# A change to a kernel

A Trainium2 kernel in raw Bass. Each change is traced through the code before it is run; then its result is given, and at the end why.

## The inputs

The reference program's inputs, by name, type and shape:

~~~text
x: float32 [12500, 256]
src: int32 [200000]
dst: int32 [200000]
edge_weight: float32 [200000]
L0_gnn_W1: float32 [256, 256]
L0_gnn_b1: float32 [256]
L0_gnn_W2: float32 [256, 256]
L0_gnn_b2: float32 [256]
L0_ffn_router_w: float32 [8, 256]
L0_ffn_w1: float32 [8, 256, 256]
L0_ffn_b1: float32 [8, 256]
L0_ffn_w2: float32 [8, 256, 256]
L0_ffn_b2: float32 [8, 256]
~~~

## The kernel

This version passes the check below. Parts that the changes do not touch are left out, as marked.

~~~python
from contextlib import ExitStack
import concourse.bass as bass
from concourse import mybir
F32 = mybir.dt.float32
I32 = mybir.dt.int32
U32 = mybir.dt.uint32
ALU = mybir.AluOpType
ACT = mybir.ActivationFunctionType
AX = mybir.AxisListType
P = 128
N, D, NEDGE, NEXP = 12500, 256, 200000, 8
KD = D // P
NB = -(-N // P)
NP = NB * P
LAST = N - (NB - 1) * P
GE = 512
GT = GE // P
R = 4
MR = 4
NI = 98
NG = NI * R
NT = NG * GT
LO, HI = 16, 6
W = LO * HI
GQ = 98
GC = NG // GQ
FULLC = NEDGE // (GQ * GE)
REST = NEDGE - FULLC * GQ * GE
RESTQ, RESTE = REST // GE, REST % GE
PAD = P
DUMMY = PAD + NP
ACCW = DUMMY + P
DTOP, DNONE = NB + 1, NB
EPS = 1e-5
TINY = 1.2e-38
CH = 24
DT = 2
XS = 7
YS = 14
SG = 8
QG = 4
ST = SG * GT
NS = NG // SG
SB = 10
LOW = (W - LO) // LO
OC = NP // LO + LOW
OH = -(-OC // 2)
DENSE = (39,16,12)
PH = len(DENSE)
GD = sum(DENSE)
ND = GD * GT
FIRST = [sum(DENSE[:p]) for p in range(PH + 1)]
WT = 4
DW = 128
PIECES = 2
HB = NB // PIECES
KW = WT * HB
HOT = 4
TB = 3
AHEAD = 2
FINAL = 1
SHORT = R * (NI - 1) + FINAL - (NG - GD)
PER = [R - 1] * SHORT + [R] * (NI - 1 - SHORT) + [FINAL]
CUM = [sum(PER[:i]) for i in range(NI + 1)]
NG1 = CUM[NI]
NS1 = 98
NSL = max(NS1, NI)
TILES = 3
BLOCKS = 4
GAP = 3
EARLY, AT_SLOT = 2, 87
NG2 = NG1
PER2 = PER
CUM2 = [sum(PER2[:i]) for i in range(NI + 1)]
ORDER2 = [*range(NB - 1, NB - 1 - AT_SLOT, -1), *range(EARLY - 1, -1, -1), *range(NB - 1 - AT_SLOT, EARLY - 1, -1)]
WIN, ROOM, RING = 64, 128, 192
CAP = 4096
RE = CAP + P
FILL, FILLS = 4, NEXP * RE // P // 4
BEHIND, KEEP = 10, 16
VISITS = [[(0, 1, 2), (3, 4, 5), (6, 7)][k % 3] for k in range(NI - 2)] + [(0, 1, 2, 3), tuple(range(NEXP))]
TILES2 = [e for v in VISITS for e in v]
TAT = [sum(len(v) for v in VISITS[:k]) for k in range(NI + 1)]
def done_by(c):
    two = [[n for n, x in enumerate(TILES2) if n >= TAT[c - 1] and x == e][0:2][-1] for e in range(NEXP)]
    return max(two)
assert RING == ROOM + WIN and FILLS * FILL * P == NEXP * RE and FILLS < NI and CUM2[NI] == NG2 and len(VISITS) == NI and BEHIND + 2 < KEEP
assert all(v == tuple(range(v[0], v[0] + len(v))) for v in VISITS)
assert NG1 == NG - GD and 0 < SHORT < NI - 2 and KW <= 512 and NS1 >= NI and GD <= GQ and PIECES * HB == NB and TILES <= HOT
assert NB % 2 == 0 and NG * GE >= NEDGE and FULLC == GC - 1 and R * GT == 16 and NI == NB == YS * (NI // YS) == 2 * NS and NB // XS == YS and NG == NS * SG == GQ * QG and QG == GC
def dense_places():
    tiles, tile_at, block_at, sum_at, n = [], [], [], [], R
    for p, groups in enumerate(DENSE):
        for c in range(PIECES):
            tiles += [(p, c, t) for t in range(FIRST[p] * GT, FIRST[p + 1] * GT)]
            tile_at += [n + t // TILES for t in range(groups * GT)]
            n = tile_at[-1] + 1
            block_at += [n + b // BLOCKS for b in range(HB)]
            n = block_at[-1] + 1
            sum_at.append(n)
            n += GAP
    return tiles, tile_at, block_at, sum_at
TILE, TILE_AT, BLOCK_AT, SUM_AT = dense_places()
CHUNKS = -(-HB // BLOCKS)
QUAD_AT = [BLOCK_AT[c * HB + b] for c in range(PH * PIECES) for b in range(0, HB, BLOCKS)]
QUADS = len(QUAD_AT)
BLOCKS1 = PH * PIECES * HB
PASSES = -(-PH // 2)
STEPS2 = PASSES * NB
STEP2_AT = [R + j * (CUM[AT_SLOT - 3] - 2 * R) // STEPS2 for j in range(STEPS2)]
SUM2_AT = [STEP2_AT[(q + 1) * NB - 1] + 1 for q in range(PASSES)]
assert SUM2_AT[-1] < CUM[AT_SLOT - 1]
assert SUM_AT[-1] < CUM[AT_SLOT + 1]
def build(nc, x, src, dst, ew, gw1, gb1, gw2, gb2, rw, ew1, eb1, ew2, eb2, out):
    ctx = ExitStack()
    def sb(name, shape, dt=F32):
        return ctx.enter_context(nc.sbuf_tensor(name, shape, dt))
    def pb(name):
        return ctx.enter_context(nc.psum_tensor(name, [P, 512], F32))
    def sem(name):
        return ctx.enter_context(nc.semaphore(name))
    ytab = [nc.dram_tensor(f"ytab{l}", [NP + l * P, D], F32).ap() for l in range(2)]
    gtab = nc.dram_tensor("gtab", [4, NG], F32).ap()
    dtab = nc.dram_tensor("dtab", [2, P], F32).ap()
    ptab = nc.dram_tensor("ptab", [1, 1], F32).ap()
    amat = nc.dram_tensor("amat", [PASSES, NB, P, 2 * DW], F32).ap()
    ytile = nc.dram_tensor("ytile", [NEXP * RE, D], F32).ap()
    accbuf = sb("accbuf", [P, KD * ACCW])
    accT = accbuf[:, :].rearrange("p (k n) -> p k n", k=KD)
    first_edge = accT[:, 0, 0:PAD]
    valid = accbuf[0:1, PAD + NP:PAD + NP + 2 * P][:, 0:2 * NSL].rearrange("o (l s) -> o l s", l=2)
    small = accbuf[0:1, KD * ACCW - P:KD * ACCW]
    old = sb("old", [P, 19 * D])
    new = sb("new", [P, 16 * D])
    resb = old[:, 11 * D:13 * D]
    past = resb[:, 0:ND]
    out_of = sb("out_of", [P, 2])
    worst = sb("worst", [1, 1])
    wbuf = sb("wbuf", [P, 2 * NEXP * KD * D])
    GW = GC * GE
    def edges_at(n):
        return wbuf[0:GQ, n * GW:(n + 1) * GW].rearrange("q (c e) -> q c e", c=GC)
    dst_f, src_f, ew_g, rel_g = (edges_at(n) for n in range(4))
    dst_i, src_i = dst_f.bitcast(I32), src_f.bitcast(I32)
    at = [0]
    def behind(words, parts=P):
        v = wbuf[0:parts, at[0]:at[0] + words]
        at[0] += words
        return v
    win = behind(QG * HI * GQ, QG * LO).rearrange("l (c s) -> l c s", s=GQ)
    ohbuf = behind(GC * OC)
    onehot = ohbuf.rearrange("q (c n) -> q c n", c=GC)
    cols = ohbuf[0:W, 0:OC]
    assert at[0] <= 3 * GW
    at[0] = 3 * GW
    winT = behind(GC * W, GQ)
    degT = behind(P, NB)
    mean2, dif, sq = behind(NB), behind(NB), behind(NB)
    lnscale, lnbias, lnsc_f, lnbi_f = behind(NB), behind(NB), dif, sq
    zeros = behind(3 * W)
    assert at[0] <= 4 * GW and GC * OC <= GC * 2 * OH
    mat = wbuf[:, 0:DW * HB]
    mat_nodes = mat.rearrange("p (h d) -> p h d", d=DW)
    at[0] = DW * HB
    key_s = [behind(KW) for u in range(HOT)]
    low_s = [behind(P) for u in range(HOT)]
    iota_k = behind(KW)
    assert at[0] <= 4 * GW
    w1_s = wbuf[:, 0:NEXP * KD * D].rearrange("p (e k n) -> p e k n", e=NEXP, k=KD)
    w2_s = wbuf[:, NEXP * KD * D:].rearrange("p (e k n) -> p e k n", e=NEXP, k=KD)
    work = old[:, 0:11 * D]
    at2 = [0]
    def tile(words):
        v = work[:, at2[0]:at2[0] + words]
        at2[0] += words
        return v
    x2, tok, free, lin = tile(D), tile(D), tile(D), tile(D)
    tokS = [tile(KD * P).rearrange("p (k n) -> p k n", k=KD) for u in range(2)]
    front = [tile(D) for u in range(2)]
    hS = tile(2 * KD * P).rearrange("p (u k n) -> p u k n", u=2, k=KD)
    aggS = tile(KD * P).rearrange("p (k n) -> p k n", k=KD)
    assert at2[0] == 11 * D
    hS2 = work[:, 8 * D:10 * D]
    low_t, key_t = work[:, 5 * D:5 * D + ND], [work[:, 8 * D - ND:8 * D], past]
    assert 2 * ND <= 3 * D
    at2[0] = 0
    def row(words):
        return tile(words)[0:1, :]
    rows = row(4 * NG).rearrange("o (t g) -> o t g", t=4)
    one = row(1)
    xcum = row(NG + 1)
    taken = row(2 * (NSL + 1)).rearrange("o (l s) -> o l s", l=2)
    slotf = row(5 * NSL).rearrange("o (t s) -> o t s", t=5)
    plain = row(1)
    assert at2[0] <= 11 * D
    srcT = sb("srcT", [P, NT], I32)
    relT = sb("relT", [P, NT])
    ewT = sb("ewT", [P, NT])
    msg = sb("msg", [P, MR * GT, D])
    sel = sb("sel", [P, R * GT, W])
    msgw = msg[:, :, :].rearrange("p c n -> p (c n)")
    loT, hiT, dstT = msgw[:, 0:NT], msgw[:, NT:2 * NT], new[:, 3 * D:3 * D + NT]
    NH = NB // 2
    stats = msgw[:, 2 * NT:2 * NT + NH * 6].rearrange("p (b t) -> p b t", t=6)
    minus_mean, square_sum = (msgw[:, 2 * NT + (6 + n) * NH:2 * NT + (7 + n) * NH] for n in range(2))
    lo_i, hi_i = loT.bitcast(I32), hiT.bitcast(I32)
    y1 = msg[:, 0:YS, :]
    selw = sel[:, :, :].rearrange("p c w -> p (c w)")
    onelo = selw[:, 0:2 * DT * P].rearrange("p (h k n) -> p h k n", h=2, k=DT)
    onehi = selw[:, 2 * DT * P:2 * DT * (P + NB)].rearrange("p (h k n) -> p h k n", h=2, k=DT)
    wlo = selw[:, 0:2 * ST * LO].rearrange("p (h k n) -> p h k n", h=2, k=ST)
    whi = selw[:, 2 * ST * LO:2 * ST * (LO + HI)].rearrange("p (h k n) -> p h k n", h=2, k=ST)
    xidx = sb("xidx", [P, GT], I32)
    xrel = sb("xrel", [P, GT])
    ident = sb("ident", [P, P])
    iota = sb("iota", [P, 2 * P])
    gmin = sb("gmin", [GQ, GC])
    gmax = sb("gmax", [GQ, GC])
    ints = sb("ints", [GQ, GC], I32)
    gbase = sb("gbase", [GQ, GC])
    gextra = sb("gextra", [GQ, GC])
    gcol = sb("gcol", [GQ, GC])
    tbase = sb("tbase", [1, NG], I32)
    textra = sb("textra", [1, NG + 1], I32)
    tgeneral = sb("tgeneral", [1, 1], I32)
    tgeneral2 = sb("tgeneral2", [1, 1], I32)
    tslot = sb("tslot", [1, 2, NSL], I32)
    tmat = sb("tmat", [1, ND], I32)
    tcol = sb("tcol", [1, PH], I32)
    is_plain = sb("is_plain", [P, 1])
    dinv = sb("dinv", [P, NB + 2])
    gw = [old[:, (13 + 2 * l) * D:(15 + 2 * l) * D].rearrange("p (k n) -> p k n", k=KD) for l in range(2)]
    gb = [old[:, 17 * D:18 * D], sb("gb1", [P, D])]
    rwT = sb("rwT", [P, KD, NEXP])
    b1_s = sb("b1_s", [P, NEXP, KD])
    b2_last = sb("b2_last", [P, 2 * D])
    b2_s = [*(old[:, (12 + e) * D:(13 + e) * D] for e in range(4)), *(new[:, (1 + e) * D:(2 + e) * D] for e in range(2)),
            *(b2_last[:, e * D:(e + 1) * D] for e in range(2))]
    xS = [sb(f"xS{u}", [P, D]) for u in range(2)]
    yS = xS
    unread = [t.rearrange("p (k n) -> p k n", k=KD) for t in (xS[1][:, :], b2_s[-1][:, :])]
    ring = old[:, 0:12 * D].rearrange("p (e k c) -> p e k c", e=NEXP, k=KD)
    agg2 = old[:, 16 * D:17 * D].rearrange("p (k n) -> p k n", k=KD)
    tok2, place2 = old[:, 17 * D:18 * D], old[:, 18 * D:19 * D]
    tokS2 = agg2
    before, ones = new[:, 0:P], new[:, P:2 * P]
    hidS = [new[:, (3 + u) * D:(4 + u) * D].rearrange("p (k n) -> p k n", k=KD) for u in range(2)]
    ysb = [new[:, (5 + u) * D:(6 + u) * D] for u in range(2)]
    got = [[new[:, (7 + 2 * u + c) * D:(8 + 2 * u + c) * D] for c in range(2)] for u in range(2)]
    x22 = new[:, 11 * D:12 * D]
    rows_in = [new[:, (3 + u * BLOCKS) * D:(3 + (u + 1) * BLOCKS) * D].rearrange("p (r n) -> p r n", r=BLOCKS) for u in range(TB)]
    rows2 = [new[:, (12 + u) * D:(13 + u) * D] for u in range(2)]
    mats2 = [new[:, (14 + u) * D:(15 + u) * D] for u in range(2)]
    TOT, STARTS, RANK, BASE, CNT = (slice(8 * n, 8 * n + 8) for n in range(5))
    state = sb("state", [P, 64])
    eq = sb("eq", [P, 2, 2, NEXP])
    oo = sb("oo", [P, 2, NEXP])
    spot = sb("spot", [P, 2, NEXP])
    pairs = sb("pairs", [P, 2, 2, NEXP])
    loc = sb("loc", [P, 4])
    gidx = sb("gidx", [P, KEEP, 2], U32)
    wts2 = sb("wts2", [P, KEEP, 2])
    nbias = sb("nbias", [P, 1])
    var3 = sb("var3", [P, 3])
    scale3 = sb("scale3", [P, 3])
    limits = sb("limits", [1, 2, NEXP])
    most = sb("most", [1, 2, NEXP])
    bad = sb("bad", [1, 5])
    tint = sb("tint", [1, 2, 3 * NEXP], I32)
    h1, h1T = tok, tokS[0]
    res = [new[:, (7 + u) * D:(8 + u) * D] for u in range(2)]
# ... lines 272 to 290 left out
    psD = ctx.enter_context(nc.psum_tensor("psD", [P, 1024], F32))[:, :].rearrange("p (k n) -> p k n", k=KD)
# ... lines 292 to 299 left out
    def sums_of(l, n):
        return wide[n % len(wide)] if l == 0 else part[n % 2]
# ... lines 302 to 306 left out
    def hold(eng):
        eng.sem_inc(held[eng], 1)
# ... lines 309 to 363 left out
    s_mat = sem("s_mat")
    s_rowsin = [sem(f"s_rowsin{r}") for r in range(TB)]
    s_block = sem("s_block")
    s_dense = sem("s_dense")
# ... lines 368 to 373 left out
    s_added = sem("s_added")
# ... lines 375 to 431 left out
    def words(eng, ap, n, low, high, why="they were worked out of node numbers below N, within these bounds"):
        _, v = nc.values_load_multi_w_load_instructions(ap, engines=[eng.engine], min_val=low, max_val=high,
                                                        skip_runtime_bounds_check_because=why)
        return v[0:n]
    def general(eng):
        return words(eng, tgeneral[0:1, 0:1], 1, 0, 1)[0]
    def general2(eng):
        return words(eng, tgeneral2[0:1, 0:1], 1, 0, 1)[0]
    def bases_at(eng, group, n):
        return words(eng, tbase[0:1, group:group + n], n, PAD - (W - LO), DUMMY - LO)
    C1, E1, C2, E2, ROW = range(5)
    def slot_word(eng, t, k):
        low, high = {C1: (PAD, DUMMY), E1: (0, NB + 1)}[t]
        return words(eng, tslot[0:1, t, k - 1:k], 1, low, high)[0]
    class Slot:
        def __init__(self, k, u, pair=None, col=None, entry=None, row=None):
            self.k, self.u, self.pair = k, u, (k + u) // 2 if pair is None else pair
            self.col, self.entry, self.row = col, entry, row
    def late(eng, l, body):
        def places(n):
            if isinstance(n, int) and n == 0 and l == 1:
                return dict(col=PAD + N - P, entry=DTOP, row=N - P)
            c = n * -P + (NB - 1) * P
            return dict(col=c + PAD, entry=n * -1 + (NB - 1), row=c)
        slots = (NS1, NI)[l]
        for n in range(2):
            body(Slot(slots + 1 + n, (slots + 1 + n) % 2, **places(n)))
        with eng.Fori(1, NB // 2) as j:
            for u in range(2):
                body(Slot(j * 2 + (slots + 1 + u), (slots + 1 + u) % 2, pair=j + (slots // 2 + 1), **places(j * 2 + u)))
    def wait(eng, s, count):
        if not isinstance(count, int):
            eng.wait_ge(s, count)
        elif count > 0:
            eng.wait_ge(s, count)
    def parts_of(q):
        return min(2, PH - 2 * q)
    def landed2(j):
        r = j % 2
        return 16 * (len(range(r, QUADS, TB)) + 2 * (j // 2 + 1))
    def quad_of(j):
        return j // HB * CHUNKS + j % HB // BLOCKS
    def blocks_of(u):
        return min(BLOCKS, HB - u % CHUNKS * BLOCKS)
    def blocks_through(u):
        return u // CHUNKS * HB + min(HB, (u % CHUNKS + 1) * BLOCKS)
    def uses(k):
        return (k + 1) // 2
    def stored(eng, n):
        wait(eng, m_ystore[0], 16 * ((n + 1) // 2))
        wait(eng, m_ystore[1], 16 * (n // 2))
    def node_rows(k):
        b = ORDER2[k - 1]
        return b, P if b < NB - 1 else LAST
    def stand(eng, slot):
        if not isinstance(slot.k, int):
            hold(eng)
    NTR = 4 * GC
    def xblock(b, n=P):
        return accT[0:n, :, PAD + b * P:PAD + (b + 1) * P]
    turns = [(a, c) for c in range(GC) for a in range(2)] + [(a, c) for a in (2, 3) for c in range(GC)]
    @block.sync
    def _(sp):
# ... lines 495 to 507 left out
        def further(l):
            with sp.Fori(0, NG) as g:
                sp.wait_ge(s_xfree[l], g + 1)
                hold(sp)
                sp.dma_start(xidx[:, :], srcT[:, bass.ds(g * GT, GT)]).then_inc(s_xidx[l], 16)
        def store_y2(s):
            sp.wait_ge(s_y2, s.k)
            wait(sp, s_y2out, s.k * 16 - 16)
            stand(sp, s)
            sp.dma_start(ytab[1][bass.ds(s.col - PAD, P), :], yS[s.u][:, :]).then_inc(s_y2out, 16)
        def load_x2(s):
            wait(sp, s_x2, s.k - 2)
            stand(sp, s)
            sp.dma_start(xS[s.u][:, :], x[bass.ds(s.row, P), :]).then_inc(s_xl[s.u], 16)
        def store_out(s):
            sp.wait_ge(s_yadd, s.k * NEXP)
            wait(sp, s_out, s.k * 16 - 16)
            stand(sp, s)
            sp.dma_start(out[bass.ds(s.row, P), :], res[s.u][:, :]).then_inc(s_out, 16)
        def both(s):
            load_x2(s)
            store_out(s)
        def load_rows(u):
            b, n = u // CHUNKS % PIECES * HB + u % CHUNKS * BLOCKS, blocks_of(u)
            if u >= TB:
                sp.wait_ge(s_block, blocks_through(u - TB))
            sp.dma_start(rows_in[u % TB][:, 0:n, :], ytab[0][b * P:(b + n) * P, :].rearrange("(r p) d -> p r d", p=P))\
                .then_inc(s_rowsin[u % TB], 16)
        def store_mat(u):
            p, c, b, n = u // (PIECES * CHUNKS), u // CHUNKS % PIECES, u % CHUNKS * BLOCKS, blocks_of(u)
            if b == 0:
                sp.wait_ge(s_mat, sum(place <= QUAD_AT[u] for place in TILE_AT))
            to = amat[p // 2, c * HB + b:c * HB + b + n, :, p % 2 * DW:(p % 2 + 1) * DW].rearrange("b p d -> p b d")
            sp.dma_start(to, mat_nodes[:, b:b + n, :]).then_inc(s_matout, 16)
# ... lines 542 to 569 left out
        def load_x(k):
            b, n = node_rows(k)
            wait(sp, s_x2, k - 2)
            sp.dma_start(xS[k % 2][0:n, :], x[b * P:b * P + n, :]).then_inc(s_xl[k % 2], 16)
        def store_tile(n, k):
            e, u = TILES2[n], n % 2
            if n == TAT[k - 1]:
                sp.wait_ge(m_ints, k)
            row = words(sp, tint[0:1, k % 2, 2 * NEXP + e:2 * NEXP + e + 1], 1, 0, NEXP * RE - P)[0]
            sp.wait_ge(m_yC, n + 1)
            stored(sp, n - 2)
            sp.dma_start(ytile[bass.ds(row, P), :], ysb[u]).then_inc(m_ystore[u], 16)
        def store_sum(c):
            b, n = node_rows(c)
            sp.wait_ge(m_sum, c)
            sp.dma_start(out[b * P:b * P + n, :], got[c % 2][1][0:n, :]).then_inc(m_out[c % 2], 16)
        def load_dense(j):
            b, u, width = j % NB, j % 2, DW * parts_of(j // NB)
            sp.wait_ge(s_block, BLOCKS1 + max(0, j - 1))
            sp.dma_start(rows2[u], ytab[1][b * P:(b + 1) * P, :]).then_inc(s_rowsin[u], 16)
            sp.dma_start(mats2[u][:, 0:width], amat[j // NB, b, :, 0:width]).then_inc(s_rowsin[u], 16)
# ... lines 591 to 654 left out
        def gather(q, g):
            r = q % MR
            wait(pool, s_part, q - MR + 1)
            for j in range(GT):
                pool.indirect_dma_start(msg[:, r * GT + j, :], None, ytab[q >= NG1], bass.IndirectOffsetOnAxis(
                    ap=srcT[:, g * GT + j:g * GT + j + 1].bitcast(U32), axis=0)).then_inc(s_msg[r], 16)
        def further(l):
            pool.wait_ge(s_part, NG1 + l * NG2)
            with pool.Fori(0, NG) as g:
                pool.wait_ge(s_xidx[l], g * 16 + 16)
                hold(pool)
                for j in range(GT):
                    pool.indirect_dma_start(msg[:, j, :], None, ytab[l], bass.IndirectOffsetOnAxis(
                        ap=xidx[:, j:j + 1].bitcast(U32), axis=0)).then_inc(s_xmsg[l], 16)
# ... lines 669 to 677 left out
        def rows_of(c):
            u = c % 2
            pool.wait_ge(m_place, c)
            stored(pool, done_by(c) + 1)
            wait(pool, m_out[u], 16 * (uses(c) - 1))
            for n in range(2):
                pool.indirect_dma_start(got[u][n], None, ytile, bass.IndirectOffsetOnAxis(
                    ap=gidx[:, c % KEEP, n:n + 1], axis=0)).then_inc(m_got[u], 16)
# ... lines 686 to 696 left out
    def _(act):
# ... lines 698 to 715 left out
        def means(i):
            b = 2 * i + 1
            act.wait_ge(s_x[b // XS], XS * 16)
            wait(act, s_mean, i)
            act.activation(unread[0], xblock(b), ACT.Copy, scale=-1.0 / D,
                           accum_out=minus_mean[:, i:i + 1]).then_inc(s_mean, 1)
        def squares(i):
            act.wait_ge(s_mean, i + 1)
            wait(act, s_square, i)
            act.activation(unread[1], xblock(2 * i + 1), ACT.Square, bias=minus_mean[:, i:i + 1],
                           accum_out=square_sum[:, i:i + 1]).then_inc(s_square, 1)
# ... lines 727 to 765 left out
        def sums(l, s):
            wait(act, s_lin[l], s.k - 1)
            if l == 0:
                wait(act, s_y2C, s.k - 2)
            stand(act, s)
            act.activation(aggS[:, :, :], accT[:, :, bass.ds(s.col, P)], ACT.Copy).then_inc(s_agg[l], 1)
        def hidden1(s):
            act.wait_ge(s_h1T, s.k)
            wait(act, s_tab, s.k - 1)
            stand(act, s)
            act.activation(h1T[:, :, :], ps_h1.rearrange("p (k n) -> p k n", k=KD), ACT.Copy).then_inc(s_h1C, 1)
        def table2(s):
            act.wait_ge(s_tab, s.k)
            wait(act, s_y2out, (s.k - 2) * 16)
            wait(act, s_y2T, s.k - 2)
            stand(act, s)
            act.activation(yS[s.u][:, :], ps_tab, ACT.Copy).then_inc(s_y2, 1)
        def back(s, taken):
            act.wait_ge(s_y2T, s.k)
            act.wait_ge(s_agg[0], taken)
            stand(act, s)
            act.activation(accT[:, :, bass.ds(s.col, P)], ps_y2.rearrange("p (k n) -> p k n", k=KD), ACT.Copy).then_inc(s_y2C, 1)
        def token(s):
            act.wait_ge(s_tokT, s.k)
            wait(act, s_h, (s.k - 2) * NEXP)
            wait(act, s_lg, s.k - 2)
            stand(act, s)
            act.activation(tokS[s.u][:, :, :], ps_tok.rearrange("p (k n) -> p k n", k=KD), ACT.Copy).then_inc(s_tokC, 1)
        def tanh(s):
            act.wait_ge(s_gap, s.k)
            wait(act, s_comb, s.k - 1)
            stand(act, s)
            act.activation(th[:, :], gap[:, :], ACT.Tanh, scale=0.5).then_inc(s_th, 1)
        def gelu(s, e):
            act.wait_ge(s_h, (s.k - 1) * NEXP + e + 1)
            wait(act, s_y, (s.k - 1) * NEXP + e - 1)
            stand(act, s)
            for m in range(KD):
                g = act.activation(hS[:, e % 2, m, :], psH[e % 2][:, m * P:(m + 1) * P], ACT.Gelu, bias=b1_s[:, e, m:m + 1])
            g.then_inc(s_gelu, 1)
        def late0(s):
            sums(0, s)
            hidden1(s)
            table2(s)
            back(s, s.k)
        def late1(s):
            sums(1, s)
            token(s)
            tanh(s)
            for e in range(NEXP):
                gelu(s, e)
# ... lines 817 to 819 left out
        for k in range(1, NS1 + 2):
            last, s = s, Slot(k, k % 2, col=slot_word(act, C1, k)) if k <= NS1 else None
            if last:
                hidden1(last)
                table2(last)
            if k == AT_SLOT + 1:
                act.wait_ge(s_dense, PH * PIECES)
                act.wait_ge(s_matout, MOUT + PH * PIECES * CHUNKS * 16)
# ... lines 828 to 840 left out
        def sums2(k):
            b = ORDER2[k - 1]
            wait(act, s_lg, k - 1)
            act.wait_ge(s_added, NG1 + CUM2[min(k, NI)])
            act.activation(agg2, xblock(b), ACT.Copy).then_inc(s_agg[1], 1)
        def to_rings(k):
            act.wait_ge(m_ints, k)
            begin = words(act, tint[0:1, k % 2, 0:NEXP], NEXP, 0, 2 * P)
            at_c = words(act, tint[0:1, k % 2, NEXP:2 * NEXP], NEXP, 0, ROOM)
            act.wait_ge(m_sorted, k)
            wait(act, m_ring, k - 1)
            wait(act, m_moved, TAT[k - 1])
            for e in range(NEXP):
                t = act.activation(ring[:, e, :, bass.ds(at_c[e], WIN)], psD[:, :, bass.ds(begin[e], WIN)], ACT.Copy)
            t.then_inc(m_ring, 1)
        def token2(k):
            act.wait_ge(m_norm, k)
            wait(act, s_front, k - 1)
            act.activation(tok2, x22, ACT.Identity, scale=rs[:, :], bias=nbias[:, :]).then_inc(s_tok, 1)
        def turned2(k):
            act.wait_ge(s_tokT, k)
            act.activation(tokS2, ps_tok2.rearrange("p (k n) -> p k n", k=KD), ACT.Copy).then_inc(s_tokC, 1)
        def gelu2(n, j):
            e = TILES2[n]
            act.wait_ge(m_h, n + 1)
            wait(act, m_y, n - 1)
            for m in range(KD):
                g = act.activation(hidS[n % 2][:, m, :], psH[j % 2][:, m * P:(m + 1) * P], ACT.Gelu, bias=b1_s[:, e, m:m + 1])
            g.then_inc(m_gelu, 1)
        def move_up(n):
            e = TILES2[n]
            act.activation(ring[:, e, :, 0:WIN], ring[:, e, :, P:P + WIN], ACT.Copy).then_inc(m_moved, 1)
        def tanh2(k):
            act.wait_ge(s_gap, k)
            wait(act, s_th, k - 1)
            act.activation(th[:, :], gap[:, :], ACT.Tanh, scale=0.5).then_inc(s_th, 1)
# ... lines 877 to 908 left out
    def _(pe):
# ... lines 910 to 925 left out
        def window_columns(c):
            if c == 0:
                pe.wait_ge(s_edgeC, NTR)
                pe.wait_ge(s_win, len(wbanks))
            wait(pe, s_winC, c - 1)
            for k in range(HI):
                t = pe.transpose(psH[c % 2][0:GQ, k * QG * LO:(k + 1) * QG * LO], win[:, c * HI + k, :], ident[0:QG * LO, 0:QG * LO])
            t.then_inc(s_winT, 1)
        def node_columns(c):
            pe.wait_ge(s_winC, c + 1)
            pe.wait_ge(s_onehot, c + 1)
            if c == 0:
                pe.wait_ge(s_past, 3)
            for u in range(2):
                to = min(OC, (u + 1) * OH)
                m = pe.matmul(cbanks[u][0:W, 0:to - u * OH], winT[:, c * W:(c + 1) * W], onehot[0:GQ, c, u * OH:to],
                              start=(c == 0), stop=(c == GC - 1))
            return m
# ... lines 944 to 986 left out
        def deg_step(j, h, first, last):
            pe.wait_ge(s_onelo, j * 2 + h + 1)
            pe.wait_ge(s_onehi, j * 2 + h + 1)
            for k in range(DT):
                m = pe.matmul(degs, onehi[:, h, k, :], onelo[:, h, k, :], start=first and k == 0,
                              stop=last and k == DT - 1, skip_group_check=True)
            m.then_inc(s_degmm, 1)
# ... lines 994 to 1011 left out
        def sums(l, s):
            pe.wait_ge(s_agg[l], s.k)
            wait(pe, s_linD[l], s.k - 1)
            if l == 0:
                wait(pe, s_y2, s.k - 1)
            stand(pe, s)
            for k in range(KD):
                if l == 0:
                    m = pe.matmul(ps_lin, aggS[:, k, :], gw[0][:, k, :], start=(k == 0), stop=(k == KD - 1))
                else:
                    m = pe.transpose(ps_lin[:, k * P:(k + 1) * P], aggS[:, k, :], ident[:, :])
            m.then_inc(s_lin[l], 1)
        def turn_h1(s):
            pe.wait_ge(s_h1, s.k)
            wait(pe, s_y2C, s.k - 1)
            stand(pe, s)
            for k in range(KD):
                t = pe.transpose(ps_h1[:, k * P:(k + 1) * P], h1[:, k * P:(k + 1) * P], ident[:, :])
            t.then_inc(s_h1T, 1)
        def table2(s):
            pe.wait_ge(s_h1C, s.k)
            pe.wait_ge(s_linD[0], s.k)
            stand(pe, s)
            for k in range(KD):
                m = pe.matmul(ps_tab, h1T[:, k, :], gw[1][:, k, :], start=(k == 0), stop=(k == KD - 1))
            m.then_inc(s_tab, 1)
        def turn_y2(s):
            pe.wait_ge(s_y2, s.k)
            wait(pe, s_y2C, s.k - 1)
            stand(pe, s)
            for k in range(KD):
                t = pe.transpose(ps_y2[:, k * P:(k + 1) * P], yS[s.u][:, k * P:(k + 1) * P], ident[:, :])
            t.then_inc(s_y2T, 1)
        def turn_tok(s):
            pe.wait_ge(s_tok, s.k)
            wait(pe, s_tokC, s.k - 1)
            wait(pe, s_lgD, s.k - 1)
            stand(pe, s)
            for k in range(KD):
                t = pe.transpose(psT[:, k * P:(k + 1) * P], tok[:, k * P:(k + 1) * P], ident[:, :])
            t.then_inc(s_tokT, 1)
        def logits(s):
            pe.wait_ge(s_tokC, s.k)
            wait(pe, s_lgD, s.k - 1)
            stand(pe, s)
            for k in range(KD):
                m = pe.matmul(ps_lg, tokS[s.u][:, k, :], rwT[:, k, :], start=(k == 0), stop=(k == KD - 1))
            m.then_inc(s_lg, 1)
        def hidden(s, e):
            if e == 0:
                pe.wait_ge(s_tokC, s.k)
            wait(pe, s_gelu, (s.k - 1) * NEXP + e - 1)
            stand(pe, s)
            for m in range(KD):
                for k in range(KD):
                    mm = pe.matmul(psH[e % 2][:, m * P:(m + 1) * P], w1_s[:, e, k, m * P:(m + 1) * P], tokS[s.u][:, k, :],
                                   start=(k == 0), stop=(k == KD - 1))
            mm.then_inc(s_h, 1)
        def project(s, e):
            pe.wait_ge(s_gelu, (s.k - 1) * NEXP + e + 1)
            wait(pe, s_yadd, (s.k - 1) * NEXP + e - 1)
            stand(pe, s)
            for m in range(KD):
                mm = pe.matmul(psY[e % 2][:, 0:D], hS[:, e % 2, m, :], w2_s[:, e, m, :], start=(m == 0), stop=(m == KD - 1))
            mm.then_inc(s_y, 1)
        def products(slot, tile0, sel0):
            for h in range(KD):
                for j in range(GT):
                    m = pe.matmul(slot[:, h * W:(h + 1) * W], msg[:, tile0 + j, h * P:(h + 1) * P], sel[:, sel0 + j, :],
                                  start=(j == 0), stop=(j == GT - 1))
            return m
        def group(l, n):
            q = l * NG1 + n
            r = q % R
            m = q % MR
            pe.wait_ge(s_msg[m], (q // MR + 1) * (16 * GT))
            pe.wait_ge(s_sel, q + 1)
            if l == 1:
                pe.wait_ge(s_added, q - 1)
            products(sums_of(l, n), m * GT, r * GT).then_inc(s_part, 1)
        def further(l):
            def windows(x0, x1):
                with pe.Fori(x0, x1) as n:
                    pe.wait_ge(s_xsel[l], n + 1)
                    hold(pe)
                    products(part[0], 0, 0).then_inc(s_xpart[l], 1)
# ... lines 1098 to 1113 left out
        def late0(s):
            sums(0, s)
            turn_h1(s)
            table2(s)
            turn_y2(s)
        def late1(s):
            sums(1, s)
            turn_tok(s)
            logits(s)
            for e in range(NEXP):
                hidden(s, e)
                if e:
                    project(s, e - 1)
            project(s, NEXP - 1)
        def outer(b):
            pe.wait_ge(s_hot, b + 1)
            wait(pe, s_mat, b - 1)
            pe.matmul(psY[b % 2][:, 0:KW], low_s[b % HOT], key_s[b % HOT], start=True, stop=True).then_inc(s_outer, 1)
        def dense(j):
            b = j % HB
            if b == 0:
                pe.wait_ge(s_mat, sum(place <= BLOCK_AT[j] for place in TILE_AT))
            u = quad_of(j)
            rows = rows_in[u % TB][:, b % BLOCKS, :]
            pe.wait_ge(s_rowsin[u % TB], (u // TB + 1) * 16)
            for k in range(KD):
                m = pe.matmul(psY[k][:, 0:DW], rows[:, k * P:(k + 1) * P], mat[:, b * DW:(b + 1) * DW],
                              start=b == 0, stop=b == HB - 1)
            m.then_inc(s_block, 1)
        def group1(n):
            group(0, n)
            for b, at_n in enumerate(TILE_AT):
                if at_n == n:
                    outer(b)
            for j, at_n in enumerate(BLOCK_AT):
                if at_n == n:
                    dense(j)
# ... lines 1151 to 1172 left out
        def lin2(k):
            pe.wait_ge(s_agg[1], k)
            wait(pe, m_rankC, k - 1)
            for m in range(KD):
                t = pe.transpose(ps_lin2[:, m * P:(m + 1) * P], agg2[:, m, :], ident[:, :])
            t.then_inc(s_lin[1], 1)
        def turn_tok2(k):
            pe.wait_ge(s_tok, k)
            pe.wait_ge(s_linD[1], k)
            for m in range(KD):
                t = pe.transpose(ps_tok2[:, m * P:(m + 1) * P], tok2[:, m * P:(m + 1) * P], ident[:, :])
            t.then_inc(s_tokT, 1)
        def logits2(k):
            pe.wait_ge(s_tokC, k)
            for m in range(KD):
                t = pe.matmul(ps_lg2, tokS2[:, m, :], rwT[:, m, :], start=(m == 0), stop=(m == KD - 1))
            t.then_inc(s_lg, 1)
        def rank2(k):
            pe.wait_ge(m_pairs, k)
            pe.matmul(ps_rank[:, 0:2 * NEXP], ones, oo[:, :, :].rearrange("p a e -> p (a e)"), start=True, stop=True)
            pe.matmul(ps_rank[:, 2 * NEXP:3 * NEXP], before, oo[:, 0, :], start=True, stop=True).then_inc(m_rank, 1)
        def sort2(k):
            pe.wait_ge(m_place, k)
            wait(pe, m_gelu, TAT[k - 1])
            for m in range(KD):
                t = pe.matmul(psD[:, m, 0:D], tok2[:, m * P:(m + 1) * P], place2, start=True, stop=True)
            t.then_inc(m_sorted, 1)
        def hidden2(n, j, k):
            e = TILES2[n]
            pe.wait_ge(m_ring, k)
            if j > 1:
                pe.wait_ge(m_gelu, n - 1)
            for m in range(KD):
                for kk in range(KD):
                    t = pe.matmul(psH[j % 2][:, m * P:(m + 1) * P], w1_s[:, e, kk, m * P:(m + 1) * P], ring[:, e, kk, 0:P],
                                  start=(kk == 0), stop=(kk == KD - 1))
            t.then_inc(m_h, 1)
        def project2(n):
            e = TILES2[n]
            pe.wait_ge(m_gelu, n + 1)
            wait(pe, m_yC, n - 1)
            for m in range(KD):
                t = pe.matmul(psY[n % 2][:, 0:D], hidS[n % 2][:, m, :], w2_s[:, e, m, :], start=(m == 0), stop=(m == KD - 1))
            t.then_inc(m_y, 1)
        def dense2(j):
            q, b, u = j // NB, j % NB, j % 2
            width = DW * parts_of(q)
            if b == 0:
                wait(pe, s_dense, PH * PIECES + q if q else 0)
            pe.wait_ge(s_rowsin[u], landed2(j))
            for k in range(KD):
                m = pe.matmul(psT[:, k * D:k * D + width], rows2[u][:, k * P:(k + 1) * P], mats2[u][:, 0:width],
                              start=b == 0 and k == 0, stop=b == NB - 1 and k == KD - 1, skip_group_check=True)
            m.then_inc(s_block, 1)
        def step2(n):
            group(1, n)
            for j, at_n in enumerate(STEP2_AT):
                if at_n == n:
                    dense2(j)
# ... lines 1232 to 1286 left out
    def _(v):
        n_chain = [0]
        def link(ins):
            n_chain[0] += 1
            ins.then_inc(s_chain, 1)
            v.wait_ge(s_chain, n_chain[0])
# ... lines 1293 to 1316 left out
        def digits(numbers, low, tiles=slice(0, NT), by_number=False):
            link(v.tensor_copy(hi_i[:, tiles], numbers[:, tiles]))
            to, frm = lo_i[:, tiles], hi_i[:, tiles]
            if by_number:
                to = to.rearrange("p (s k r) -> p s k r", k=GT, r=QG)
                frm = frm.rearrange("p (s r k) -> p s k r", k=GT, r=QG)
            link(v.tensor_scalar(to, frm, 2 ** low - 1, None, ALU.bitwise_and))
            v.tensor_copy(loT[:, tiles], lo_i[:, tiles])
            link(v.tensor_scalar(hi_i[:, tiles], hi_i[:, tiles], low, None, ALU.arith_shift_right))
            link(v.tensor_copy(hiT[:, tiles], hi_i[:, tiles]))
        def one_hot(out, n, digit, t, tiles):
            return v.tensor_tensor(out, iota[:, 0:n].unsqueeze(1).broadcast_to([P, tiles, n]),
                                   digit[:, bass.ds(t, tiles)].unsqueeze(2).broadcast_to([P, tiles, n]), ALU.is_equal)
        def ends():
            link(v.tensor_reduce(gmin[:, :], dst_f, axis=AX.X, op=ALU.min))
            link(v.tensor_tensor(gextra[:, :], gbase[:, :], gmin[:, :], ALU.subtract))
            link(v.tensor_scalar(gextra[:, :], gextra[:, :], float(W - 1), None, ALU.add))
            link(v.tensor_copy(ints[:, :], gextra[:, :]))
            link(v.tensor_scalar(ints[:, :], ints[:, :], 5, None, ALU.arith_shift_right))
            link(v.tensor_copy(gextra[:, :], ints[:, :]))
            link(v.tensor_scalar(gextra[:, :], gextra[:, :], 683.0, None, ALU.mult))
            link(v.tensor_copy(ints[:, :], gextra[:, :]))
            link(v.tensor_scalar(ints[:, :], ints[:, :], 11, None, ALU.arith_shift_right))
            link(v.tensor_copy(gextra[:, :], ints[:, :]))
            v.sem_inc(s_gout, 3)
        def tables():
# ... lines 1343 to 1360 left out
            link(v.tensor_scalar(fits[:, 0:PH], fits[:, 0:PH], float(DW - WT), None, ALU.is_le))
            link(v.tensor_scalar(fits[:, PH + 1:PH + 2], fits[:, PH + 1:PH + 2], float(P * EARLY), None, ALU.is_ge))
            link(v.tensor_scalar(low, low, 0.0, None, ALU.is_ge))
            link(v.tensor_tensor(fits[:, 0:PH], fits[:, 0:PH], low, ALU.mult))
# ... lines 1365 to 1379 left out
            link(v.tensor_scalar(block, block, -1.0, float(NB - 1), ALU.mult, ALU.add))
            more = block_i.bitcast(F32)[:, 0, AT_SLOT:NI - 1]
            link(v.tensor_scalar(more, block[:, 0, AT_SLOT:NI - 1], float(AT_SLOT), float(EARLY), ALU.is_ge, ALU.mult))
            link(v.tensor_tensor(block[:, 0, AT_SLOT:NI - 1], block[:, 0, AT_SLOT:NI - 1], more, ALU.add))
            link(v.memset(block[:, :, NI - 1:NSL], float(NB)))
            for l in range(2):
# ... lines 1386 to 1394 left out
        def slots():
# ... lines 1396 to 1398 left out
            first1 = first[:, 0, :]
            back_to = AT_SLOT - NB
            link(v.tensor_scalar(slotf[0:1, ROW, :], first1, float(AT_SLOT), float(-EARLY - back_to), ALU.is_ge, ALU.mult))
            link(v.tensor_scalar(slotf[0:1, C2, :], first1, float(AT_SLOT + EARLY), float(back_to), ALU.is_ge, ALU.mult))
            link(v.tensor_tensor(slotf[0:1, ROW, :], slotf[0:1, ROW, :], slotf[0:1, C2, :], ALU.add))
            link(v.scalar_tensor_tensor(slotf[0:1, E1, :], slotf[0:1, ROW, :], 1.0, first1, ALU.add, ALU.add))
# ... lines 1405 to 1409 left out
        def statistics(i):
            v.wait_ge(s_x[2 * i // XS], XS * 16)
            v.bn_stats(stats[:, i, :], xblock(2 * i)).then_inc(s_stats, 1)
        LAG = 4
# ... lines 1414 to 1501 left out
        def selection(q):
            g, r = NG - 1 - (q if q < NG1 else q - NG1), q % R
            wait(v, s_part, q - R + 1)
            for j in range(GT):
                t = v.tensor_scalar(sel[:, r * GT + j, :], iota[:, 0:W], relT[:, g * GT + j:g * GT + j + 1],
                                    ewT[:, g * GT + j:g * GT + j + 1], ALU.is_equal, ALU.mult)
            t.then_inc(s_sel, 1)
        def add(q, base):
            v.wait_ge(s_part, q + 1)
            wait(v, s_added, q)
            to = accT[:, :, bass.ds(base, W)]
            sums = sums_of(0, q) if q < NG1 else sums_of(1, q - NG1)
            v.tensor_tensor(to, to, sums[:, 0:KD * W].rearrange("p (k w) -> p k w", k=KD), ALU.add).then_inc(s_added, 1)
# ... lines 1515 to 1530 left out
            def begin(g):
                x0, x1 = words(v, textra[0:1, bass.ds(g, 2)], 2, 0, NG * (NP // W + 1), why=None)
                return words(v, tbase[0:1, bass.ds(g, 1)], 1, PAD - (W - LO), DUMMY - LO)[0], x0, x1
            def end(g):
                hold(v)
                v.wait_ge(s_xmsg[l], g * (16 * GT) + 16 * GT)
                hold(v)
                v.sem_inc(s_xfree[l], 1)
# ... lines 1539 to 1556 left out
            def __init__(self, s):
                self.s, self.at, self.n = s, (s.k - 1) * CH, 0
            def __call__(self, ins):
                self.n += 1
                ins.then_inc(s_ln, 1)
                v.wait_ge(s_ln, self.at + self.n)
                stand(v, self.s)
            def end(self):
                assert self.n < CH
                v.sem_inc(s_ln, CH - self.n)
        def linear(l, s):
            v.wait_ge(s_lin[l], s.k)
            stand(v, s)
            v.scalar_tensor_tensor((lin, x2)[l][:, :], ps_lin, dinv[:, bass.ds(s.entry, 1)], gb[l][:, :], ALU.mult, ALU.add)\
                .then_inc(s_linD[l], 1)
        def hidden1(s):
            v.wait_ge(s_linD[0], s.k)
            wait(v, s_h1T, s.k - 1)
            stand(v, s)
            v.tensor_scalar(h1[:, :], lin[:, :], 0.0, dinv[:, bass.ds(s.entry, 1)], ALU.max, ALU.mult).then_inc(s_h1, 1)
        def residual(s):
            v.wait_ge(s_linD[1], s.k)
            v.wait_ge(s_xl[s.u], s.pair * 16)
            stand(v, s)
            v.scalar_tensor_tensor(x2[:, :], x2[:, :], 0.0, xS[s.u][:, :], ALU.max, ALU.add).then_inc(s_x2, 1)
        def moments(s, then):
            v.wait_ge(s_x2, s.k)
            stand(v, s)
            then(v.bn_stats(st1[:, :], x2[:, :]))
            then(v.bn_aggr(mv1[:, :], st1[:, :]))
            then(v.tensor_scalar(var1[:, :], mv1[:, 1:2], EPS, None, ALU.add))
            then(v.tensor_scalar(halfi[:, :], var1[:, :].bitcast(I32), 1, None, ALU.arith_shift_right))
            then(v.tensor_scalar(rs[:, :].bitcast(I32), halfi[:, :], -1.0, float(0x5f3759df), ALU.mult, ALU.add))
        def newton(s, then):
            then(v.tensor_scalar(nt1[:, :], rs[:, :], rs[:, :], var1[:, :], ALU.mult, ALU.mult))
            then(v.tensor_scalar(nt2[:, :], nt1[:, :], -0.5, 1.5, ALU.mult, ALU.add))
            then(v.tensor_tensor(rs[:, :], rs[:, :], nt2[:, :], ALU.mult))
        def token(s):
            wait(v, s_tokT, s.k - 1)
            stand(v, s)
            v.tensor_scalar(tok[:, :], x2[:, :], mv1[:, 0:1], rs[:, :], ALU.subtract, ALU.mult).then_inc(s_tok, 1)
        def start_sum(s):
            v.wait_ge(s_tok, s.k)
            stand(v, s)
            v.tensor_tensor(front[s.u][:, :], x2[:, :], tok[:, :], ALU.add).then_inc(s_front, 1)
        def router(s, then):
            v.wait_ge(s_lg, s.k)
            stand(v, s)
            v.tensor_copy(lg[:, :], ps_lg).then_inc(s_lgD, 1)
            v.wait_ge(s_lgD, s.k)
            stand(v, s)
            then(v.max(top[:, :], lg[:, :]))
            v.tensor_tensor(gap[:, :], top[:, 0:1], top[:, 1:2], ALU.subtract).then_inc(s_gap, 1)
            then(v.max_index(topi[:, :], top[:, :], lg[:, :]))
            then(v.tensor_copy(topf[:, :], topi[:, 0:2]))
        def weights(s, then):
            v.wait_ge(s_th, s.k)
            stand(v, s)
            v.tensor_scalar(wts[:, 0:1], th[:, :], 0.5, 0.5, ALU.mult, ALU.add)
            then(v.tensor_scalar(wts[:, 1:2], th[:, :], -0.5, 0.5, ALU.mult, ALU.add))
            v.tensor_scalar(pick[:, :], iota[:, 0:NEXP], topf[:, 0:1], wts[:, 0:1], ALU.is_equal, ALU.mult)
            then(v.tensor_scalar(comb[s.u][:, :], iota[:, 0:NEXP], topf[:, 1:2], wts[:, 1:2], ALU.is_equal, ALU.mult))
            v.tensor_tensor(comb[s.u][:, :], comb[s.u][:, :], pick[:, :], ALU.add).then_inc(s_comb, 1)
        def share(s, e, biases_before):
            v.wait_ge(s_y, (s.k - 1) * NEXP + e + 1)
            wait(v, s_yadd, (s.k - 1) * NEXP + e)
            v.wait_ge(s_bias, (s.k - 1) * NEXP + biases_before)
            if e == NEXP - 1:
                wait(v, s_out, (s.k - 2) * 16)
            stand(v, s)
            v.scalar_tensor_tensor((front if e < NEXP - 1 else res)[s.u][:, :], psY[e % 2][:, 0:D], comb[s.u][:, e:e + 1],
                                   front[s.u][:, :], ALU.mult, ALU.add).then_inc(s_yadd, 1)
        def bias(s, e, shares_before):
            if e == 0:
                v.wait_ge(s_comb, s.k)
                v.wait_ge(s_front, s.k)
            else:
                v.wait_ge(s_bias, (s.k - 1) * NEXP + e)
            if shares_before:
                v.wait_ge(s_yadd, (s.k - 1) * NEXP + shares_before)
            stand(v, s)
            v.scalar_tensor_tensor(front[s.u][:, :], b2_s[e][:, :], comb[s.u][:, e:e + 1], front[s.u][:, :],
                                   ALU.mult, ALU.add).then_inc(s_bias, 1)
        def late0(s):
            linear(0, s)
            hidden1(s)
# ... lines 1643 to 1674 left out
        def hot(b):
            _, c, t = TILE[b]
            wait(v, s_outer, b - HOT + 1)
            v.tensor_scalar(low_s[b % HOT], iota[:, 0:P], low_t[:, t:t + 1], None, ALU.is_equal)
            v.tensor_scalar(key_s[b % HOT], iota_k, key_t[c][:, t:t + 1], ewT[:, t:t + 1], ALU.is_equal, ALU.mult).then_inc(s_hot, 1)
        def to_matrix(b, place):
            v.wait_ge(s_outer, b + 1)
            wait(v, s_mat, b)
            to = mat_nodes[:, :, bass.ds(place, WT)]
            v.tensor_tensor(to, to, psY[b % 2][:, 0:KW].rearrange("p (h d) -> p h d", d=WT), ALU.add).then_inc(s_mat, 1)
        def dense_sums(n, column):
            v.wait_ge(s_block, (n + 1) * HB)
            for k in range(KD):
                to = accT[:, k, bass.ds(column, DW)]
                t = v.scalar_tensor_tensor(to, psY[k][:, 0:DW], is_plain[:, 0:1], to, ALU.mult, ALU.add)
            t.then_inc(s_dense, 1)
            if n + 1 < PH * PIECES:
                v.wait_ge(s_matout, MOUT + (n + 1) * CHUNKS * 16)
                link(v.memset(mat, 0.0))
# ... lines 1694 to 1735 left out
        def linear2(k):
            b, _ = node_rows(k)
            v.wait_ge(s_lin[1], k)
            then(v.scalar_tensor_tensor(x22, ps_lin2, dinv[:, b:b + 1], gb[1][:, :], ALU.mult, ALU.add))
            v.sem_inc(s_linD[1], 1)
            v.wait_ge(s_xl[k % 2], uses(k) * 16)
            then(v.scalar_tensor_tensor(x22, x22, 0.0, xS[k % 2][:, :], ALU.max, ALU.add))
            v.sem_inc(s_x2, 1)
        def moments2(k):
            then(v.bn_stats(st1[:, :], x22))
            then(v.bn_aggr(mv1[:, :], st1[:, :]))
            then(v.scalar_tensor_tensor(var3[:, :], mv1[:, 1:2].broadcast_to([P, 3]), EPS, scale3[:, :], ALU.add, ALU.mult))
            then(v.tensor_scalar(halfi[:, :], var3[:, 0:1].bitcast(I32), 1, None, ALU.arith_shift_right))
            then(v.tensor_scalar(rs[:, :].bitcast(I32), halfi[:, :], -1.0, float(0x5f3759df - (2 ** 31)), ALU.mult, ALU.add))
        def newton2(n):
            then(v.tensor_scalar(nt1[:, :], rs[:, :], rs[:, :], var3[:, n:n + 1], ALU.mult, ALU.mult))
            then(v.scalar_tensor_tensor(rs[:, :], nt1[:, :], 3.0, rs[:, :], ALU.subtract, ALU.mult))
        def norm2(k):
            v.scalar_tensor_tensor(nbias[:, :], mv1[:, 0:1], -1.0, rs[:, :], ALU.mult, ALU.mult).then_inc(m_norm, 1)
        def front2(k):
            b, _ = node_rows(k)
            v.wait_ge(s_tok, k)
            v.tensor_tensor(xblock(b), x22.rearrange("p (k n) -> p k n", k=KD), tok2.rearrange("p (k n) -> p k n", k=KD), ALU.add)\
                .then_inc(s_front, 1)
        def router2(k):
            v.wait_ge(s_lg, k)
            then(v.tensor_copy(lg[:, :], ps_lg2))
            then(v.max(top[:, :], lg[:, :]))
            v.tensor_tensor(gap[:, :], top[:, 0:1], top[:, 1:2], ALU.subtract).then_inc(s_gap, 1)
            then(v.max_index(topi[:, :], top[:, :], lg[:, :]))
            then(v.tensor_copy(topf[:, :], topi[:, 0:2]))
            number = iota[:, 0:NEXP].unsqueeze(1).broadcast_to([P, 2, NEXP])
            chosen = topf[:, :].unsqueeze(2).broadcast_to([P, 2, NEXP])
            v.tensor_tensor(eq[:, 0, :, :], number, chosen, ALU.is_equal)
            then(v.tensor_tensor(eq[:, 1, :, :], number, chosen, ALU.is_gt))
            v.tensor_tensor(oo[:, :, :], eq[:, :, 0, :], eq[:, :, 1, :], ALU.add).then_inc(m_pairs, 1)
        def weights2(k):
            v.wait_ge(s_th, k)
            v.tensor_scalar(wts2[:, k % KEEP, 0:1], th[:, :], 0.5, 0.5, ALU.mult, ALU.add)
            v.tensor_scalar(wts2[:, k % KEEP, 1:2], th[:, :], -0.5, 0.5, ALU.mult, ALU.add)
# ... lines 1776 to 1807 left out
        def sum2(c):
            b, _ = node_rows(c)
            v.wait_ge(m_got[c % 2], uses(c) * 32)
            first, second = (t.rearrange("p (k n) -> p k n", k=KD) for t in got[c % 2])
            then(v.scalar_tensor_tensor(first, first, wts2[:, c % KEEP, 0:1], xblock(b), ALU.mult, ALU.add))
            v.scalar_tensor_tensor(second, second, wts2[:, c % KEEP, 1:2], first, ALU.mult, ALU.add).then_inc(m_sum, 1)
        def dense_sums2(n):
            v.wait_ge(s_block, BLOCKS1 + (n + 1) * NB)
            for p in range(parts_of(n)):
                column = words(v, tcol[0:1, 2 * n + p:2 * n + p + 1], 1, PAD, DUMMY)[0]
                for k in range(KD):
                    to = accT[:, k, bass.ds(column, DW)]
                    then(v.scalar_tensor_tensor(to, psT[:, k * D + p * DW:k * D + (p + 1) * DW], is_plain[:, 0:1], to, ALU.mult, ALU.add))
            v.sem_inc(s_dense, 1)
        def result2(n):
            v.wait_ge(m_y, n + 1)
            stored(v, n - 1)
            v.tensor_tensor(ysb[n % 2], psY[n % 2][:, 0:D], b2_s[TILES2[n]], ALU.add).then_inc(m_yC, 1)
# ... lines 1826 to 1831 left out
            def turn2(r):
                if r < per:
                    q = NG1 + CUM2[i] + r
                    add(q, bases[per - 1 - r])
                    if q + R < NG1 + NG2:
                        selection(q + R)
                    for n, at_n in enumerate(SUM2_AT):
                        if NG1 + at_n == q:
                            dense_sums2(n)
# ... lines 1841 to 1888 left out
_INS = ["x", "src", "dst", "edge_weight", "L0_gnn_W1", "L0_gnn_b1", "L0_gnn_W2", "L0_gnn_b2",
        "L0_ffn_router_w", "L0_ffn_w1", "L0_ffn_b1", "L0_ffn_w2", "L0_ffn_b2"]
def kernel(**inputs):
# ... lines 1892 to 1896 left out
    for name in _INS:
        a = np.ascontiguousarray(inputs[name])
        arrays[f"in_{name}"] = a
        args.append(nc.dram_tensor(f"in_{name}", a.shape, mybir.dt.from_np(a.dtype), kind="ExternalInput").ap())
    out = nc.dram_tensor("out", [N, D], F32, kind="ExternalOutput").ap()
# ... lines 1902 to 1905 left out
~~~

## The check

Each version is built for the chip and then run in the instruction-level simulator with its race detector on. The run must end, and the outputs must be finite and agree with the reference within bounds. A version can fail by a data race, a semaphore race, a deadlock, NaN or inf, wrong values, a read of memory that it has not written, or a refusal by the build. The simulator fills memory that was never written with NaN and refuses most reads of bytes that still belong to an earlier tile.

## Change 1, to the kernel above

~~~diff
--- before.py
+++ after.py
@@ -45,7 +45,7 @@
 LOW = (W - LO) // LO
 OC = NP // LO + LOW
 OH = -(-OC // 2)
-DENSE = (39,16,12)
+DENSE = (39,16,12,10)
 PH = len(DENSE)
 GD = sum(DENSE)
 ND = GD * GT
@@ -56,7 +56,7 @@
 HB = NB // PIECES
 KW = WT * HB
 HOT = 4
-TB = 3
+TB = 2
 AHEAD = 2
 FINAL = 1
 SHORT = R * (NI - 1) + FINAL - (NG - GD)
@@ -66,9 +66,9 @@
 NS1 = 98
 NSL = max(NS1, NI)
 TILES = 3
-BLOCKS = 4
-GAP = 3
-EARLY, AT_SLOT = 2, 87
+BLOCKS = 6
+GAP = 2
+EARLY, AT_SLOT = 2, 94
 NG2 = NG1
 PER2 = PER
 CUM2 = [sum(PER2[:i]) for i in range(NI + 1)]
~~~

### Trace

1. Hunks.
   - `DENSE` gains a fourth phase of 10. This alters PH, GD, ND, SHORT, PER, CUM, NG1, tmat, tcol, low_t, key_t, amat's use, and the s_dense and s_matout totals.
   - `TB` 3 to 2: rows_in slots and s_rowsin semaphores.
   - `BLOCKS` 4 to 6: CHUNKS, QUAD_AT, and the DMA sizes.
   - `GAP` 3 to 2: the distance from a dense sum to the next piece's tiles.
   - `AT_SLOT` 87 to 94: ORDER2, STEP2_AT, and the slot tables.

2. Constants. GD=77, ND=308, SHORT=389-315=74. PER is 74 threes, 23 fours and a 1, so CUM[98]=222+92+1=315=NG1. Also 74<96 and 77<=98. `2 * ND <= 3 * D` is 616<=768. These asserts hold.

3. Places, with CHUNKS=9.
   - Phase 0: tiles 4..55, blocks 56..64, sum 65; then 67..118, 119..127, sum 128.
   - Phase 1: sums 161 and 194. Phase 2: sums 221 and 248.
   - Phase 3: tiles 250..263, blocks 264..272, sum 273; tiles 275..288, blocks 289..297, sum 298.
   - CUM[95]=222+84=306>298.
   - PASSES stays 2. CUM[91]=290, so the last STEP2_AT is 4+280=284 and SUM2_AT is [144, 285]. CUM[93]=298>285. The build asserts pass.

4. Does rows_in run out of `new`? Slot 0 is 3D..9D and slot 1 is 9D..15D, the same end as 3*4 blocks. It overlaps rows2 at 12D and 13D and mats2[0] at 14D. `sp.wait_ge(s_block, BLOCKS1 + max(0, j - 1))` starts at 392, after every dense() matmul.

5. Do the row semaphores still count? QUADS=72, 36 per semaphore. Load u=2 waits for blocks_through(0)=6. Load 71 waits for blocks_through(69), i.e. 7*49+42=385. Its consumer waits for (35+1)*16=576. landed2(0)=16*(36+2)=608 and landed2(1)=608. Two DMAs share one semaphore there, but the full total is awaited. These agree.

6. Can fewer slots stall SP in a cycle? Load u waits for quad u-2, while quad u needs only its own rows and s_mat. The placement by AHEAD is left out, so no cycle is shown.

7. GAP: `outer` overwrites psY, which dense_sums reads. PE may run ahead of Vector, and the gate is `pe.wait_ge(s_hot, b + 1)`. `hot` waits for s_outer b-3. Three tiles per place and HOT=4 keep it from leading far. Its place is left out; a lead of one place, at SUM_AT+1, comes after the sum.

8. Second layer, pass 1 is now two phases wide: parts_of(1)=2, width 256. psT columns are 0:256 and 256:512, mats2 is D=256 wide, and amat is 2*DW wide. The only start is at b==0, k==0. By the Trainium skill's PSUM rule it clears the whole bank's bits, so k=1 overwrites first, then accumulates. Both amat halves of index 1 are stored, for p=2 and p=3. Act's total is 8*9*16 above MOUT, which is 72 stores.

9. Workspaces. low_t is 1280..1588 and key_t[0] 1740..2048, both inside 5D..8D. low_t newly reaches `one` and xcum on partition 0. key_t[0] already covered xcum's end, and the writers' order is left out. `past` ends 52 words into b2_s[0]'s place, where 12 overlapped before. fits needs index PH+1=5; its width is left out. tcol and tmat scale with PH and ND.

10. AT_SLOT=94: ORDER2 is 97..4, then 1, 0, 3, 2, a total of 98. `sums2` waits for NG1+CUM2[k]. Block 4 at slot 94 has only 302 of 315 groups added, and block 3 at slot 97 has 314. Whether a late group still touches those blocks depends on the destinations. The DENSE ratios suggest a distribution dense at low nodes, where blocks 6 to 3 could come too early. This schedule depended on data before as well. general2 and the runtime flags add another path when the plan does not hold. The test sits in `tables`, left out, with fits against `float(DW - WT)` and `P * EARLY` showing its style. A failed plan should cost time, not values.

11. Dense columns against slots already taken: a fourth phase of 128 columns after three of at most about 124 ends near node 500, below block 4 at 512. Act waits at slot 95 for s_dense 8, and Vector's sum 298 falls before CUM[95]=306, so the order matches.

12. Weighing. No printed line gives a certain fault. The riskiest changed access is the reuse of two larger rows_in slots, closed by `sp.wait_ge(s_block, blocks_through(u - TB))`. The remaining doubts are the early reads of step 10, giving wrong values if unguarded, then the unseen width of fits and SP's order. The forecast is a pass, with moderate confidence.

Verdict before the run: it passes the check (chance of passing: 64 in 100).

### Result

The version failed with a data race.

~~~text
RaceCondition: Single-core race (core 0)
WRITE(accbuf) without proper synchronization with prior op READ(accbuf) which is Activation instruction #2790, but this WRITE is only synchronized with Activation instructions through #2789.
Prior Instruction I-31513 : ACT Activation wait:S[s_added]>=609 out=[dt.float32@old_set+4096:[[4864, 128], [1, 256]]] in=[dt.float32@accbuf_set+896:[[25600, 128], [12800, 2], [1, 128]], 0, 1, 0] func=ActivationFunctionType.Copy  update:S[s_agg1]++1
Current Instruction I-78289 : DVE TensorTensor out=[dt.float32@accbuf_set:R[DVE_tmp_78292][[25600, 128], [12800, 2], [1, 96]]] in=[dt.float32@accbuf_set:R[DVE_tmp_78292][[25600, 128], [12800, 2], [1, 96]], dt.float32@part0_set:[[512, 128], [1, 192]]] op=AluOpType.add  update:S[s_added]++1
~~~

## Trying a fix

Step 10 doubted the right place: blocks 6 to 3 read early. The read at offset 896 is PAD + 6 * P, block 6, `sums2(92)`, waiting for NG1 + CUM2[92] = 315 + 294 = 609. A later `add` through part0 writes 96 columns there. AT_SLOT = 94 set it off.

~~~diff
--- before.py
+++ after.py
@@ -69,9 +69,9 @@
 BLOCKS = 6
 GAP = 2
-EARLY, AT_SLOT = 2, 94
+EARLY, AT_SLOT, AT_SLOT2 = 3, 94, 90
 NG2 = NG1
 PER2 = PER
 CUM2 = [sum(PER2[:i]) for i in range(NI + 1)]
-ORDER2 = [*range(NB - 1, NB - 1 - AT_SLOT, -1), *range(EARLY - 1, -1, -1), *range(NB - 1 - AT_SLOT, EARLY - 1, -1)]
+ORDER2 = [*range(NB - 1, NB - 1 - AT_SLOT2, -1), *range(EARLY - 1, -1, -1), *range(NB - 1 - AT_SLOT2, EARLY - 1, -1)]
 WIN, ROOM, RING = 64, 128, 192
 CAP = 4096
@@ -108,7 +108,7 @@
 PASSES = -(-PH // 2)
 STEPS2 = PASSES * NB
-STEP2_AT = [R + j * (CUM[AT_SLOT - 3] - 2 * R) // STEPS2 for j in range(STEPS2)]
+STEP2_AT = [R + j * (CUM[AT_SLOT2 - 3] - 2 * R) // STEPS2 for j in range(STEPS2)]
 SUM2_AT = [STEP2_AT[(q + 1) * NB - 1] + 1 for q in range(PASSES)]
-assert SUM2_AT[-1] < CUM[AT_SLOT - 1]
+assert SUM2_AT[-1] < CUM[AT_SLOT2 - 1]
 assert SUM_AT[-1] < CUM[AT_SLOT + 1]
 def build(nc, x, src, dst, ew, gw1, gb1, gw2, gb2, rw, ew1, eb1, ew2, eb2, out):
~~~

Layer 2 now takes blocks 2, 1, 0 at slots 91 to 93 and blocks 7 to 3 at 94 to 98, so block 3 waits for all 315 groups and block 4 for 314. SUM2_AT ends at 270, below CUM[89] = 282. If the destinations thin out as DENSE suggests, late windows stay clear. The readiness tests, which still use AT_SLOT, and EARLY = 3 in layer 1 are the main risk; a pass is somewhat likelier than not. Chance of passing: 66 in 100.

The patched version passed the check.

The run confirms that the moved reads leave no race for the tested destinations; the patched version was not run on a chip. The patch cures the order. It gives up `AT_SLOT` = 94 in layer 2 and adds no general edge from read to `add`. "SUM2_AT ends at 270" is false: 4 + 195*266//196 + 1 = 269. `EARLY` = 3 was not tested alone.

## Why change 1 failed

The rule comes from the printed waits: the count is safe only if no group beyond it still brings the block a nonzero term, and if any such `add` that touches the block is ordered after the read by something else, since `add` itself waits for `s_part` and `s_added`, not for the read. Before the change, block 6 was read at slot 94 after 312 groups, leaving g=79..67; those groups caused no race or wrong value there in the passing run.

On a chip. A chip has no other ordering either. Edges added after the read would be missing from the sums it copied. Whether this particular window held nonzero terms there is not shown.

The trace in hindsight. Step 10 found the right place, but it closed the doubt with "A failed plan should cost time, not values", assuming an unseen test covers the new order. It counted groups for blocks 4 and 3 only, although it named blocks 6 to 3; the reported read is of block 6.

The printed code allowed a comparison. Block 6 moved from slot 94 with 325-312=13 groups left to slot 92 with 21 left. The patched version reads it at slot 95, with 315-306=9 left (g=85..77).

Destination spacing could be estimated too. Step 11 puts the dense end near node 500, and the last dense phases use 12 and 10 groups per 124 columns or fewer. Going on to node 768 at about 8 to 10 groups per block takes roughly 20 groups, so 21 remaining was no safe margin. Step 12 gave wrong values as the only consequence of these reads and ranked the `rows_in` reuse as the riskiest access, and no step saw that `add` lacks a wait on the read, which the detector reports first.

To carry over. When a change reorders block reads gated only by a count of adds, recount for each moved block which groups remain, and compare with the passing version. Do not let an unseen runtime test close the gap.
